# A change to a kernel

A Trainium2 kernel in Tile. Each change is traced through the code before it is run; then its result is given, and at the end why.

## The inputs

From the reference program:

~~~python
kernel_name = 'mk_adj_preln_d1_adj_256_c98efe'
def setup_inputs(seed: int = 0):
    np.random.seed(seed)
    _w = jnp.asarray
    def _rec_inputs():
        import jax
        import jax.numpy as jnp
        _gk = jax.random.key(seed)
        x = 7.22e-05 + 1 * jax.random.normal(jax.random.fold_in(_gk, 1), (32, 512, 256), jnp.float32)
        _w = (1.0 + jnp.arange(512, dtype=jnp.float32)) ** -0.5
        _w = _w / _w.mean()
        _pij = jnp.clip(0.0625 * _w[:, None] * _w[None, :], 0.0, 1.0)
        _a = jax.random.uniform(jax.random.fold_in(_gk, 2), (32, 512, 512)) < _pij
        _a = jnp.logical_or(_a, jnp.swapaxes(_a, -1, -2))
        _a = jnp.logical_or(_a, jnp.eye(512, dtype=bool))
        _af = _a.astype(jnp.float32)
        adj = _af
        return x, adj
    x, adj = _rec_inputs()
    def _L0_gnn_setup():
        import jax, jax.numpy as jnp
        import numpy as np
        from jax import lax
        DIM = 256
        EPS = 1e-05
        def _bn(h, g, b, m, v):
            scale = g / jnp.sqrt(v + EPS)
            return h * scale[None, :, None] + (b - m * scale)[None, :, None]
        def _conv1d(h, w, pad):
            return lax.conv_general_dilated(h, w, window_strides=(1,), padding=[(pad, pad)], dimension_numbers=('NCH', 'OIH', 'NCH'))
        key = jax.random.key(seed)
        ks = jax.random.split(key, 16)
        bs, n, d = (16, 2048, DIM)
        s = 0.05
        return {'x': jax.random.normal(ks[0], (bs, n, d), jnp.float32), 'mask': jnp.ones((bs, n, n), jnp.float32), 'w_se': jax.random.normal(ks[1], (3, d), jnp.float32) * s, 'b_se': jnp.zeros((3,), jnp.float32), 'conv1_w': jax.random.normal(ks[2], (d, d, 1), jnp.float32) * s, 'bn1_g': jnp.ones((d,), jnp.float32), 'bn1_b': jnp.zeros((d,), jnp.float32), 'bn1_m': jnp.zeros((d,), jnp.float32), 'bn1_v': jnp.ones((d,), jnp.float32), 'conv2_w': jax.random.normal(ks[3], (d, d, 17), jnp.float32) * s, 'bn2_g': jnp.ones((d,), jnp.float32), 'bn2_b': jnp.zeros((d,), jnp.float32), 'bn2_m': jnp.zeros((d,), jnp.float32), 'bn2_v': jnp.ones((d,), jnp.float32), 'w_msg': jax.random.normal(ks[4], (d, d), jnp.float32) * s, 'b_msg': jnp.zeros((d,), jnp.float32), 'w_ih': jax.random.normal(ks[5], (3 * d, 2 * d), jnp.float32) * s, 'b_ih': jnp.zeros((3 * d,), jnp.float32), 'w_hh': jax.random.normal(ks[6], (3 * d, d), jnp.float32) * s, 'b_hh': jnp.zeros((3 * d,), jnp.float32)}
    _L0_gnn_all = _L0_gnn_setup()
    _L0_gnn_in = {k: v for k, v in _L0_gnn_all.items() if k in ('w_se', 'b_se', 'conv1_w', 'bn1_g', 'bn1_b', 'bn1_m', 'bn1_v', 'conv2_w', 'bn2_g', 'bn2_b', 'bn2_m', 'bn2_v', 'w_msg', 'b_msg', 'w_ih', 'b_ih', 'w_hh', 'b_hh', )}
    del _L0_gnn_all
    return {
        "x": x,
        "adj": adj,
        "L0_gnn_w_se": _L0_gnn_in["w_se"],
        "L0_gnn_b_se": _L0_gnn_in["b_se"],
        "L0_gnn_conv1_w": _L0_gnn_in["conv1_w"],
        "L0_gnn_bn1_g": _L0_gnn_in["bn1_g"],
        "L0_gnn_bn1_b": _L0_gnn_in["bn1_b"],
        "L0_gnn_bn1_m": _L0_gnn_in["bn1_m"],
        "L0_gnn_bn1_v": _L0_gnn_in["bn1_v"],
        "L0_gnn_conv2_w": _L0_gnn_in["conv2_w"],
        "L0_gnn_bn2_g": _L0_gnn_in["bn2_g"],
        "L0_gnn_bn2_b": _L0_gnn_in["bn2_b"],
        "L0_gnn_bn2_m": _L0_gnn_in["bn2_m"],
        "L0_gnn_bn2_v": _L0_gnn_in["bn2_v"],
        "L0_gnn_w_msg": _L0_gnn_in["w_msg"],
        "L0_gnn_b_msg": _L0_gnn_in["b_msg"],
        "L0_gnn_w_ih": _L0_gnn_in["w_ih"],
        "L0_gnn_b_ih": _L0_gnn_in["b_ih"],
        "L0_gnn_w_hh": _L0_gnn_in["w_hh"],
        "L0_gnn_b_hh": _L0_gnn_in["b_hh"],
    }
~~~

## The kernel

This version passes the check below. Parts that the changes do not touch are left out, as marked.

~~~python
from contextlib import ExitStack
import concourse.bass as bass
import concourse.tile as tile
from concourse import mybir
from concourse.masks import make_identity
from concourse._compat import with_exitstack
F32 = mybir.dt.float32
BF16 = mybir.dt.bfloat16
AF = mybir.ActivationFunctionType
ALU = mybir.AluOpType
PSUM = bass.MemoryType.PSUM
P = 128
EPS = 1e-5
# ... lines 14 to 16 left out
    ("bn1_g", 2), ("bn2_g", 2), ("bn1_b", 2), ("bn2_b", 2),
    ("bn1_m", 2), ("bn2_m", 2), ("bn1_v", 2), ("bn2_v", 2),
    ("b_ih", 6), ("b_hh", 6),
]
_COL = {}
_NCOL = 0
for _n, _w in _VECS:
    _COL[_n] = _NCOL
    _NCOL += _w
from itertools import islice
# ... lines 27 to 33 stand in the diff
TURNED = 8
LEAD = 9
LONE = 6
HALF = 256
ORDER = (3, 0, 4, 2, 1)
GSCALE = (0.5, -0.5, -1.0 / 6.0, 1.0 / 6.0, 1.0)
@with_exitstack
def kernel_body(
    ctx: ExitStack,
# ... lines 43 to 55 left out
):
    nc = tc.nc
    B, N, D = x.shape
    NT = N // P
    ND = D // P
    NH, NZ, RV = ND * UG, 2 * ND * UG, ND * (UG + 1)
    def sizes(g):
        nu = STARTS[g + 1] - STARTS[g]
# ... lines 64 to 79 left out
    def met(name, r):
        for k, end in MADE.get(name, {}).items():
# ... lines 82 to 85 left out
    def done(*tiles):
        at = 0.0
        for a in tiles:
            for k, end in met(a.tensor.name, region(a)):
                if k[4]:
                    at = max(at, end + HAND)
        return at
    def after(who, outs, ins):
        at = 0.0
        for a in ins:
            for k, end in met(a.tensor.name, region(a)):
                if k[4]:
                    at = max(at, end if k[5] == who else end + HAND)
        for a in outs:
            at = max(at, BORN.get(a.tensor.name, 0.0))
            for k, end in met(a.tensor.name, region(a)):
                if k[5] != who:
                    at = max(at, end + HAND)
        return at
    def note(who, outs, ins, end):
        for a in ins:
            MADE.setdefault(a.tensor.name, {})[(*region(a), False, who)] = end
        for a in outs:
            r, known = region(a), MADE.setdefault(a.tensor.name, {})
            for k, _ in list(met(a.tensor.name, r)):
                if r[0] <= k[0] and k[1] <= r[1] and r[2] <= k[2] and k[3] <= r[3]:
                    del known[k]
            known[(*r, True, who)] = end
    class Pool:
        def __init__(self, pool, bufs, on_dram=False, on_psum=False):
            self.pool, self.bufs, self.rings = pool, bufs, {}
            self.on_dram, self.on_psum = on_dram, on_psum
            self.made, self.born = [], 0.0
        def tile(self, shape, dtype, **more):
            t = self.pool.tile(shape, dtype, **more)
            self.made.append(t.tensor.name)
            BORN[t.tensor.name] = self.born
            if self.on_psum:
                ON_PSUM.add(t.tensor.name)
            if self.on_dram:
                ON_DRAM.add(t.tensor.name)
            elif "name" in more:
                ring = self.rings.setdefault(more["name"], [])
                n = more.get("bufs", self.bufs)
                if len(ring) >= n:
                    BORN[t.tensor.name] = released(ring[-n]) + HAND
                ring.append(t.tensor.name)
            return t
        def over(self):
            return max(map(released, self.made)) + HAND
        def free(self, name, bufs=None):
            ring, n = self.rings.get(name, []), bufs or self.bufs
            return released(ring[-n]) + HAND if len(ring) >= n else 0.0
    ON_DRAM, ON_PSUM = set(), set()
    def pool_of(where, name, bufs, **more):
        pool = where.enter_context(tc.tile_pool(name=name, bufs=bufs, **more))
        return Pool(pool, bufs, more.get("space") == bass.MemoryType.DRAM, more.get("space") == PSUM)
    const = pool_of(ctx, "const", 1)
    front = pool_of(ctx, "front", 2)
# ... lines 145 to 158 left out
    class Engine:
        def __init__(self, name, engine, fixed, each, tail):
            self.name, self.engine, self.free = name, engine, 0.9
            self.fixed, self.each, self.tail = fixed, each, tail
        def dma_start(self, dst, src, **more):
            run = 4 * min(dst.ap[-1][1], src.ap[-1][1])
            name = "P" if self.name == "POOL" else "H"
            lanes = LANES.setdefault(name, [0.0] * 8)
            at = max(self.free, after("DMA", [dst], [src]), lanes[0])
            if name == "P":
                issue = (1.56 if more else 0.66) if run < 512 else 0.78 if run == 1024 else 0.55
# ... lines 170 to 173 left out
            flow = (self.free + (2.6 if name == "P" else 1.85), 4 * elements(dst) * dst.shape[0] / rate)
# ... lines 175 to 180 left out
                if (arrives, cost) == flow:
                    break
            lanes.pop(0)
            lanes.append(end)
            end += 1.0
            note("DMA", [dst], [src], end)
            self.engine.dma_start(dst, src, **more)
            return end
        def __getattr__(self, op):
# ... lines 190 to 196 stand in the diff
                if self.name == "ACT" and len(some) > 1 and some[1].tensor.name not in ON_PSUM:
                    fixed += 0.025
# ... lines 199 to 205 stand in the diff
    pool, sp = Engine("POOL", nc.gpsimd, 1.1, 0.0003, 0.0), Engine("SP", nc.sync, 0.0, 0.0, 0.0)
    narrow = False
    def on_pe(out, ins, took):
        nonlocal now
        now = max(now, after("PE", [out], ins)) + took
        more = 0.15 if took < 0.1 and elements(out) > P else 0.0
        note("PE", [out], ins, now + 0.163 + more)
    def matmul(ps, lhsT, rhs, **more):
        nonlocal narrow
# ... lines 215 to 217 left out
        nc.tensor.matmul(ps, lhsT, rhs, **more)
# ... lines 219 to 246 left out
    def store_at(t, dst, src):
        todo = [lambda: pool.dma_start(dst, src)]
# ... lines 249 to 256 left out
    XS, HT, HB, HR, HR_AT, HG, XN, XR = {}, {}, {}, {}, {}, {}, {}, {}
    NORMS, NORM_AT, HTS = {}, {}, []
    scaled = set()
    HD = {b: dram.tile([P, ND, N], F32, name=f"hd{b}") for b in range(B)}
    XD_ = {b: dram.tile([N, D], F32, name=f"xd{b}") for b in range(TURNED, B)}
    CD = {b: dram.tile([P, ND, N], F32, name=f"cd{b}") for b in range(B)}
    ND_ = {(b, d): dram.tile([P, N], F32, name=f"nd{b}_{d}") for b in range(B) for d in range(ND)}
    begun = told = 0
    def fetch(b, xs=None):
        if xs is None:
            pool_ = prep if b % 2 and b < TURNED else front
            xs = pool_.tile([P, NT, D], F32, name="x_sb" if pool_ is front else "x_odd", bufs=1)
        XS[b] = xs
        step = NT // 2 if b == 0 else NT
        for c in range(0, NT, step):
# ... lines 272 to 274 left out
    def load(b, xs=None):
        if b not in XS:
            fetch(b, xs)
        NORMS[b] = norm(b)
        NORM_AT[b] = done(XS[b])
    def row_free():
        return len(HTS) < 2 or not (HTS[-2] in HR or HTS[-2] is None and turning)
# ... lines 282 to 284 left out
    def load_row(b):
        if b not in HR and row_free():
            HTS.append(b)
            settle_stores()
            HR[b] = front.tile([P, ND, N], F32, name="hT", bufs=2)
            sp.dma_start(HR[b], HD[b])
            HR_AT[b] = done(HR[b])
    def load_graph(b):
        if b < B and b not in HG and begun > b:
            settle_stores()
            HG[b] = front.tile([P, ND, N], F32, name="hTg", bufs=1)
            sp.dma_start(HG[b], HD[b])
    def load_gates(b):
# ... lines 298 to 300 left out
        HB[b] = late.tile([P, ND, N], F32, name="hTb", bufs=2)
        sp.dma_start(HB[b], HD[b])
        HB_AT[b] = done(HB[b])
    def load_conv(b):
        if b < B and b not in XC and evacuated.get(b, 1e9) <= now:
            XC[b] = late.tile([P, ND, N], F32, name="xconv", bufs=2)
            sp.dma_start(XC[b], CD[b])
            XC_AT[b] = done(XC[b])
    def residual(b):
        if b not in XC or b in RES or now < max(XC_AT.get(b, 1e9), HB_AT.get(b, 1e9)):
            return
        dve.tensor_tensor(XC[b], XC[b], HB[b], op=ALU.add)
# ... lines 313 to 317 left out
    def load_sums(b):
        if b < B and b not in XN:
            settle_stores()
            XN[b] = late.tile([P, ND, N], F32, name="xnb", bufs=2)
            for d in range(ND):
                sp.dma_start(XN[b][:, d, :], ND_[b, d])
            XN_AT[b] = done(XN[b])
# ... lines 325 to 330 left out
    w1 = const.tile([P, ND, D], F32, name="w1")
    sp.dma_start(w1, conv1_w)
    wraw = prep.tile([P, ND, 2, 3, 3, D], F32, name="wraw")
    pool.memset(wraw[:, :, 0, 0, 0, :], 0.0)
    wflat = wraw.rearrange("p i a b c o -> p i (a b c) o")
    wmsg = const.tile([P, ND, D + 3], F32, name="wmsg")
    bmsg = const.tile([P, D + 3], F32, name="bmsg")
    ident = const.tile([P, P], F32, name="ident")
    make_identity(nc, ident)
    identb = const.tile([P, P], BF16, name="identb")
# ... lines 341 to 350 stand in the diff
        rsqrt(rs, vec[:, _COL["bn1_v"] : _COL["bn1_v"] + 2 * ND])
        return rs
    def bn_affine(rs):
        g, bb, m = (vec[:, _COL[f"bn1_{k}"] : _COL[f"bn1_{k}"] + 2 * ND] for k in "gbm")
        sc = const.tile([P, 2 * ND], F32, name="bn_scale")
        sh = const.tile([P, 2 * ND], F32, name="bn_shift")
        dve.tensor_tensor(sc, g, rs, op=ALU.mult)
        t = const.tile([P, 2 * ND], F32, name="bn_t")
        dve.tensor_tensor(t, m, sc, op=ALU.mult)
# ... lines 360 to 364 left out
    def zeros(g):
        at = input_of(g)
        for b in range(B + 1):
            v = U * b - STARTS[g]
# ... lines 369 to 373 left out
    class Graphs:
        def __init__(self):
            self.masks, self.asked = {}, 0
            self.right = front.tile([P, N], F32, name="right", bufs=1)
            halves = self.right.bitcast(BF16)
            self.augr = halves[:, :N].rearrange("p (c r k) -> p c r k", c=NT, r=4)
            self.rightb = halves[:, N:]
            self.augl = front.tile([P, NT, 32], BF16, name="augl", bufs=1)
            pool.memset(self.augr, 0.0)
            pool.memset(self.augl, 0.5)
            self.left = front.tile([P, P], BF16, name="left", bufs=1)
        def ask(self, more):
            for k in range(self.asked, min(self.asked + more, NT * B)):
                b, c = k // NT, k % NT
                m = self.masks[b, c] = front.tile([P, N], F32, name="m_sb", bufs=4)
                rows = adj[b].rearrange("(k i) m -> i k m", i=32)
                if b < TURNED:
                    sp.dma_start(m, adj[b, c * P : (c + 1) * P, :])
                for g in range(P // 32 if b >= TURNED else 0):
                    at = c * P + 32 * g
                    sp.dma_start(
                        m[32 * g : 32 * g + 32, :].rearrange("i (k j) -> i k j", j=32),
                        rows[:, :, at : at + 32],
# ... lines 397 to 402 stand in the diff
        mv = front.tile([P, NT, 2], F32, name="mv")
# ... lines 404 to 410 stand in the diff
                rsqrt(rstd[:, c + 1 - step : c + 1], mv[:, c + 1 - step : c + 1, 1])
            if c % 2:
# ... lines 413 to 424 stand in the diff
                        xs[:, c, :], xs[:, c, :], rstd[:, c : c + 1], shift[:, c : c + 1],
                        op0=ALU.mult, op1=ALU.add,
                    )
                    yield max(act.free, dve.free) + LAG
                    continue
                act.activation(
                    xs[:, c, :], xs[:, c, :], AF.Identity if b < TURNED else AF.Relu,
                    bias=shift[:, c : c + 1], scale=rstd[:, c : c + 1],
                )
                if c % 2 and c < NT - 1:
                    yield act.free + LAG if b != 1 else 0.0
    def norm_some(b):
        if now < NORM_AT[b] or b in scaled and act.free > now + BUSY:
            return False
        NORM_AT[b] = next(NORMS[b], NORM_AT[b])
        if NORMS[b].gi_frame is None:
# ... lines 441 to 443 left out
    def norm_t(b, d):
        xn = XS[b]
        if d == 0:
            settle_stores()
            HT[b] = front.tile([P, ND, N], F32, name="hT", bufs=2)
        ps = bank()
        for c in range(NT):
            turn(ps[:, c * P : (c + 1) * P], xn[:, c, d * P : (d + 1) * P])
        act.activation(HT[b][:, d, :], ps, AF.Relu)
        if d == ND - 1:
            XS.pop(b)
            if b < DIRECT:
                HG[b] = HT[b]
            store_at(act.free + 0.4, HD[b], HT[b])
    def conv1(g, b, o):
        hT = HT[b] if g == 0 else HR[b]
        v0, at = U * b - STARTS[g], input_of(g)
# ... lines 461 to 473 left out
        for q, v, k, n in parts:
            src = bass.AP(ps.tensor, ps.offset + n - n0, [ps.ap[0], (1, LEAD), (Q, k)])
            act.activation(
                at[:, q, o, v0 + v : v0 + v + k], src, AF.Relu,
                bias=bn1_sh[:, o : o + 1], scale=bn1_sc[:, o : o + 1],
            )
        if last == U:
            act.activation(
                at[:, LEAD : LEAD + N - Q * full, o, v0 + full], ps[:, Q * full - n0 : n1 - n0],
                AF.Relu, bias=bn1_sh[:, o : o + 1], scale=bn1_sc[:, o : o + 1],
            )
    def fives(src, n, rv, new, again=None):
        flat = src.rearrange("p q e -> p (q e)")
        def get(k, some=n):
            return src[:, k : k + 3 * some - 2 : 3, :]
        def sub(dst, a, b):
            if n == 2 and a > 2:
                dve.tensor_tensor(dst, over(a), get(b) if b < 3 else over(b), op=ALU.subtract)
                return
            some = n if a < 3 else n - 1
            dve.tensor_tensor(dst[:, :some, :], get(a, some), get(b, some), op=ALU.subtract)
            if a > 2:
                at = [src[:, 3 * n - 3 + b, :], flat[:, (b - 3) * rv + 1 : (b - 2) * rv + 1]]
                dve.tensor_tensor(
                    dst[:, some, :], flat[:, (a - 3) * rv + 1 : (a - 2) * rv + 1], at[b > 2],
# ... lines 499 to 503 left out
        def less2(dst, a, b):
            dve.scalar_tensor_tensor(dst, a, -2.0, b, op0=ALU.mult, op1=ALU.add)
# ... lines 506 to 529 left out
    def fives_alone(src, n, rv, t):
        flat = src.rearrange("p q e -> p (q e)")
        def each(op, ks):
            for m, some in ((slice(0, n - 1), None), (n - 1, flat)):
                def part(k):
                    if k is None:
                        return t[:, m, :]
                    if some is None or k < 3:
                        return src[:, k : k + 3 * n - 5 : 3, :] if some is None else src[:, 3 * n - 3 + k, :]
                    return flat[:, (k - 3) * rv + 1 : (k - 2) * rv + 1]
                op(t[:, m, :], *[part(k) for k in ks])
        def whole(op, ks):
            op(t, *[t if k is None else src[:, k : k + 3 * n - 2 : 3, :] for k in ks])
        def minus(a, b):
            op = lambda dst, x, y: dve.tensor_tensor(dst, x, y, op=ALU.subtract)
            (each if max(k for k in (a, b) if k is not None) > 2 else whole)(op, (a, b))
        def times(by):
            op = lambda dst, x, y: dve.scalar_tensor_tensor(dst, x, by, y, op0=ALU.mult, op1=ALU.add)
            def run(a, b):
                (each if max(k for k in (a, b) if k is not None) > 2 else whole)(op, (a, b))
# ... lines 550 to 560 left out
    def phases(name, n, rv, bufs):
        t = cv.tile([P, n * RV], F32, name=name, bufs=bufs)
        return t[:, : n * rv].rearrange("p (q e) -> p q e", e=rv)
    def x1_of(where, rv):
        t = where.tile([P, 6 * RV], F32, name="x1", bufs=1)
        return t[:, : 6 * rv].rearrange("p (q e) -> p q e", e=rv)
    def operands(g):
        rv = sizes(g)[3]
        h = h1[:, : Q * rv].rearrange("p (q e) -> p q e", q=Q)
        if g == 0:
            more = iter([cv, prep] * 2)
            firsts = fives(h, 6, rv, lambda: x1_of(next(more), rv), again=True)
        else:
            firsts = fives_alone(h, 6, rv, x1_of(cv, rv))
        for x1 in firsts:
            yield None
            if x1 is not None:
                yield from fives(x1, 2, rv, lambda: phases("x2", 2, rv, 6))
# ... lines 579 to 586 left out
    WD = [dram.tile([P, 3, ND, D], F32, name=f"wd{n}") for n in range(25)]
    def taps_of(src, new, inplace, parts):
# ... lines 589 to 591 left out
        for s in parts:
            dve.scalar_tensor_tensor(t[:, s], get(1, s), 2.0, get(0, s), op0=ALU.mult, op1=ALU.add)
            dve.scalar_tensor_tensor(t[:, s], get(2, s), 4.0, t[:, s], op0=ALU.mult, op1=ALU.add)
# ... lines 595 to 599 left out
        for s in parts:
            dve.tensor_tensor(t[:, s], get(0, s), get(1, s), op=ALU.subtract)
            dve.tensor_tensor(t[:, s], t[:, s], get(2, s), op=ALU.add)
# ... lines 603 to 605 left out
        for s in parts:
            dve.scalar_tensor_tensor(u[:, s], get(1, s), 2.0, t[:, s], op0=ALU.mult, op1=ALU.add)
# ... lines 608 to 614 left out
    def new_w():
        nonlocal taken
        taken += 1
        return cv.tile([P, ND, D], F32, name="w", bufs=RING)
    def store_w(dst, src):
        later(act.free + 0.3, lambda: pool.dma_start(dst, src))
    def store_sum(dst, a, b):
        def first():
            end = pool.dma_start(dst, a)
            later(end + 4.0, lambda: pool.dma_start(dst, b, accum_op=ALU.add))
        later(act.free + 0.3, first)
    def weights_first():
        nonlocal copies
        outer = taps_of(
            wraw.rearrange("p i a b c o -> p (i a) b c o"),
            lambda: prep.tile([P, 2 * ND, 3, D], F32, name="g", bufs=1),
            True, (slice(0, ND), slice(ND, 2 * ND)),
        )
        yield done(wraw) - 2.0
        for j1 in ORDER:
            g = next(outer)
            while g is None:
                yield 0.0
                g = next(outer)
            inner = taps_of(
                g, lambda: prep.tile([P, 2 * ND, D], F32, name="gg", bufs=2),
                False, (slice(0, 2 * ND),),
            )
            for j2 in ORDER:
                gg = next(inner)
                while gg is None:
# ... lines 646 to 652 left out
                for k in range(2):
                    half = gg.rearrange("p (i a) o -> p i a o", a=2)[:, :, k, :]
                    act.activation(w[k], half, AF.Copy, scale=GSCALE[j1] * GSCALE[j2])
# ... lines 656 to 661 left out
    def weights_again():
        for m in range(25, 25 * NG):
# ... lines 664 to 670 left out
            W_AT.append(done(*(w.values() if isinstance(w, dict) else [w])))
    again = weights_again()
    def load_weights(done):
        while len(WS) >= 25 and taken < done + RING and next(again, 0) is None:
# ... lines 675 to 684 left out
    def summed(g):
# ... lines 686 to 688 left out
        def columns(name, **more):
            return cv.tile([P, NZ], F32, name=name, **more)[:, :nz]
        def add(dst, a, b, op=ALU.add):
            SUMS.append((sums_at, lambda: dve.tensor_tensor(dst, a, b, op=op)))
        def onto(f, z, op=ALU.add):
# ... lines 694 to 696 left out
        def more(dst, a, k, b, op=ALU.add):
            SUMS.append((
                sums_at, lambda: dve.scalar_tensor_tensor(dst, a, k, b, op0=ALU.mult, op1=op)
            ))
        def both(dst, ps):
            nonlocal bank_at, sums_at
            if len(ps) == 1:
                act.activation(dst, ps[0], AF.Copy)
            else:
                for k, half in enumerate(ps):
                    n = half.shape[-1]
                    act.activation(dst[:, k * n : (k + 1) * n], half, AF.Copy)
# ... lines 709 to 711 left out
        for j1 in ORDER:
            got = yield
            sum_all(read)
            n3 = columns("n", bufs=2)
# ... lines 716 to 722 left out
            add(z[:, 0, :], z[:, 0, :], n3)
            got = yield
            both(z[:, 2, :], got)
            more(z[:, 2, :], n3, 4.0, z[:, 2, :])
            got = yield
            n2 = columns("n", bufs=2)
# ... lines 729 to 732 left out
            add(n2, n1, n2, ALU.subtract)
            more(n1, n1, 2.0, n2, ALU.subtract)
            add(zends, zends, n1[:, None, :].to_broadcast([P, 2, nz]))
            more(z[:, 1, :], n3, 2.0, n2)
            read = summed_to + len(SUMS)
            if j1 == 3:
                def first(z=z):
                    nonlocal y
                    y = cv.tile([P, 9 * NZ], F32, name="y")[:, : 9 * nz].rearrange("p (e f n) -> p e f n", e=3, f=3)
                    for f in range(3):
                        later(dve.free + 0.1, lambda f=f: act.activation(
                            y[:, :, f], z, AF.Copy, scale=float(1 << f)
# ... lines 745 to 748 left out
            else:
                for f in range(3):
                    onto(f, z, ALU.subtract if (f, j1) == (1, 2) else ALU.add)
        SUMS.append((sums_at, lambda: EVAC.extend(
            (dve.free + 0.3, y, g, b, o) for b in batches(g) for o in range(ND)
# ... lines 754 to 756 left out
    def batches(g):
        return range(STARTS[g] // U, (STARTS[g + 1] - 1) // U + 1)
    def evacuate():
# ... lines 760 to 764 left out
        v0 = U * b - STARTS[g]
# ... lines 766 to 768 left out
        if g == 0 and b < 2:
            if o == 0:
                XC[b] = late.tile([P, ND, N], F32, name="xconv", bufs=2)
            full = N // Q
            for dst, src in (
                (XC[b][:, o, : Q * full].rearrange("p (u h k) -> p k h u", h=2, k=9), ys[:, :, :, c : c + full]),
                (XC[b][:, o, Q * full :], ys[:, : N - Q * full, 0, c + full]),
            ):
                act.activation(
                    dst, src, AF.Identity, bias=bn2_sh[:, o : o + 1], scale=bn2_sc[:, o : o + 1]
# ... lines 779 to 782 left out
        part = late.tile([P, Q * U], F32, name="part", bufs=2)[:, : Q * (last - first)]
        act.activation(
            part.rearrange("p (u h k) -> p k h u", h=2, k=9),
            ys[:, :, :, c : c + last - first],
            AF.Identity, bias=bn2_sh[:, o : o + 1], scale=bn2_sc[:, o : o + 1],
# ... lines 788 to 805 left out
    def all_operands():
        for g in range(NG):
            yield from operands(g)
    xs = all_operands()
    def operand_some():
# ... lines 811 to 815 left out
        got = next(xs)
        if got is not None:
# ... lines 818 to 829 left out
    def convolution():
# ... lines 831 to 844 left out
        done = None
        def hand():
            nonlocal done, in_product
            in_product = False
            if done is not None:
                got, done = done, None
                sums.send(got)
        for g in range(NG):
            sums = summed(g)
            next(sums)
            nu, nh, nz, rv = sizes(g)
            if g == 1:
                first_ctx.close()
                cps = pool_of(ctx, "cps2", 1, space=PSUM)
                pair = [cps.tile([P, N], F32, name=f"ps_c{k}") for k in range(2)]
                matmul(pair[1][:, :NH], ident, h1[:, :NH], start=True, stop=True)
                wide = True
            for n in range(25):
                at_product = m = 25 * g + n
# ... lines 864 to 871 stand in the diff
                    late_pools()
                yield lambda: len(X2) > m and len(WS) > m
                for k in (m, m + 1):
                    if 25 <= k < len(X2) and k not in XD and k % 25 != LONE:
                        XD[k] = ends(X2[k], sizes(k // 25)[3])
                        X_AT[k] = dve.free + LAG
                yield max(X_AT[m], W_AT[m], bank_at if g > 0 else 0.0)
                if exp_waits:
                    yield lambda: not exp_waits
# ... lines 881 to 898 left out
                else:
# ... lines 900 to 904 left out
                    else:
                        product(ps[0], (2, x2[:, 1, :], 0), clear=(True, False))
                        act.activation(ps[1], ps[0], AF.Copy)
# ... lines 908 to 913 left out
                done = ps if g > 0 else [ps]
# ... lines 915 to 918 left out
                if g > 0:
                    yield lambda: done is None
            hand()
    def late_pools():
# ... lines 923 to 926 left out
        whh = late.tile([P, ND, 3 * D], F32, name="whh")
        wih = late.tile([P, 2 * ND, 3 * D], F32, name="wih")
        sp.dma_start(whh, w_hh)
        sp.dma_start(wih, w_ih)
        wsum = late.tile([P, 3, 3, D], F32, name="wsum")
# ... lines 932 to 936 left out
    def weight_sums():
        for k, w in enumerate((whh, wih[:, :ND], wih[:, ND:])):
            a11, a12 = w[:, 0, :D], w[:, 1, :D]
            a21, a22 = w[:, 0, D : 2 * D], w[:, 1, D : 2 * D]
            s1, s2, s4 = (wsum[:, k, j, :] for j in range(3))
            dve.tensor_tensor(s1, a21, a22, op=ALU.add)
# ... lines 943 to 972 left out
    def messages(b, msg, c):
        ps = bank()[:, : D + 3]
        matmul_sum(ps, [(HG[b][:, i, c * P : (c + 1) * P], wmsg[:, i, :]) for i in range(ND)])
        dve.tensor_tensor(msg[:, c, : D + 3], ps, bmsg, op=ALU.add)
        if c % 2:
            m = msg[:, c - 1 : c + 1, :D]
            later(dve.free + 0.3, lambda: act.activation(m, m, AF.Relu))
    def factors(msg):
        settle_stores()
        augl, augr, v = gr.augl, gr.augr, msg[:, :, D:]
        s = v[:, :, :3]
        sq = front.tile([P, NT, 4], F32, name="sq", bufs=1)
        parts = front.tile([P, NT, 3, 4], BF16, name="parts", bufs=1)
        dve.scalar_tensor_tensor(sq[:, :, :3], s, -1.0, s, op0=ALU.mult, op1=ALU.mult)
        dve.tensor_reduce(v[:, :, 3:4], sq[:, :, :3], axis=mybir.AxisListType.X, op=ALU.add)
        dve.tensor_copy(parts[:, :, 0, :], v)
        dve.tensor_tensor(sq, v, parts[:, :, 0, :], op=ALU.subtract)
        dve.tensor_copy(parts[:, :, 1, :], sq)
        dve.tensor_tensor(parts[:, :, 2, :], sq, parts[:, :, 1, :], op=ALU.subtract)
        dve.tensor_copy(
            augl[:, :, :27].rearrange("p c (k m i) -> p c k m i", k=3, i=3),
            parts[:, :, None, :, :3].to_broadcast([P, NT, 3, 3, 3]),
        )
        dve.tensor_copy(
            augr[:, :, 0, :27].rearrange("p c (k m i) -> p c k m i", k=3, i=3),
            parts[:, :, :, None, :3].to_broadcast([P, NT, 3, 3, 3]),
# ... lines 999 to 1001 left out
        dve.tensor_copy(augr[:, :, 1:, :], augr[:, :, :1, :].to_broadcast([P, NT, 3, 32]))
    def factors_t():
# ... lines 1004 to 1006 left out
        act.activation(gr.left, ps[:, :P], AF.Copy)
        ps = bank()
        for c in range(NT):
            turn_parts(ps[:, c * P : (c + 1) * P], gr.augr[:, c].rearrange("p r k -> p (r k)"))
        act.activation(gr.rightb, ps, AF.Copy)
    def kernel_exp(at, msg):
# ... lines 1013 to 1019 left out
        for c in range(NT):
# ... lines 1021 to 1025 left out
        for c in range(NT):
            act.activation(at[:, c, :], pss[c], AF.Exp, scale=2.0, bias=msg[:, c, D + 3 :])
    def masked(b, at, c):
        if (b, c) not in gr.masks:
            gr.ask(NT * b + c + 1 - gr.asked)
        if b < TURNED:
            m, ps = gr.masks.pop((b, c)), bank()
            for k in range(NT):
                turn(ps[:, k * P : (k + 1) * P], m[:, k * P : (k + 1) * P])
            part = at[:, :, c * P : (c + 1) * P]
            dve.tensor_tensor(part, ps.rearrange("p (k n) -> p k n", k=NT), part, op=ALU.mult)
# ... lines 1037 to 1041 left out
        dve.tensor_tensor(at[:, c, :], gr.right, at[:, c, :], op=ALU.mult)
    def gather(b, msg, at, d):
        ps = bank()
        matmul_sum(ps, [(msg[:, c, d * P : (d + 1) * P], at[:, c, :]) for c in range(NT)])
        sums = gr.right if d == 0 else at[:, 0, :]
        act.activation(sums, ps, AF.Copy)
        store_at(act.free + 0.4, ND_[b, d], sums)
    XB = x.rearrange("b (k i) d -> b i k d", i=32)
    OB = out.rearrange("b (k i) d -> b i k d", i=32)
    def blocks(t, rows, o):
        for g in range(P // 32):
            at = o * P + 32 * g
            sp.dma_start(
                t[32 * g : 32 * g + 32, :].rearrange("i (k j) -> i k j", j=32),
                rows[:, :, at : at + 32],
            )
    def load_res(b, o):
        if (b, o) not in XR:
            XR[b, o] = late.tile([P, Q * U], F32, name="part", bufs=2)[:, :N]
            blocks(XR[b, o], XB[b], o)
    def begin(b):
        nonlocal begun, turning
        if b >= TURNED:
            yield lambda: b not in NORMS
            yield NORM_AT[b]
            xs = XS.pop(b)
            pool.dma_start(XD_[b].rearrange("(c p) d -> p c d", p=P), xs)
            yield done(XD_[b])
            xb = xs.rearrange("p c d -> p (c d)").rearrange("p (o n) -> p o n", o=ND)
            for o in range(ND):
                blocks(xb[:, o, :], XD_[b].rearrange("(k i) d -> i k d", i=32), o)
            yield max(done(xb), front.free("hT", 2))
# ... lines 1074 to 1076 left out
            HT[b] = front.tile([P, ND, N], F32, name="hT", bufs=2)
            turning = True
            for o in range(ND):
                dve.transpose(HT[b][:, o, :], xb[:, o, :])
# ... lines 1081 to 1083 left out
            pool.dma_start(HD[b], HT[b])
            begun, turning = b + 1, False
# ... lines 1086 to 1095 left out
        for d in range(ND):
            yield gps.free("ps_g")
            norm_t(b, d)
            if d == ND - 1:
                begun, turning = b + 1, False
# ... lines 1101 to 1103 left out
    def rows(g, b):
        nonlocal made, made_at
        for o in range(ND):
            yield gps.free("ps_g")
            conv1(g, b, o)
            if o == ND - 1 and b == batches(g)[-1]:
                made, made_at = g + 1, act.free + LAG
            yield now
        HT.pop(b, None)
# ... lines 1113 to 1142 left out
        at = front.tile([P, NT, N], F32, name="at", bufs=1)
# ... lines 1144 to 1165 left out
    def gates(b):
# ... lines 1167 to 1196 left out
        def mix_next(r, ps_n, z, o, s):
            MIXED[0] += 1
            act.activation(
                r[:, s], ps_n[:, s], AF.Tanh,
                bias=vec[:, _COL["b_ih"] + 2 * ND + o : _COL["b_ih"] + 2 * ND + o + 1],
# ... lines 1202 to 1233 left out
        def store(y, o, s):
            for g in range(P // 32):
                at = slice(32 * g, 32 * g + 32)
                dst = OB[b][:, s.start // 32 : s.stop // 32, o * P + 32 * g : o * P + 32 * g + 32]
# ... lines 1238 to 1267 left out
        def unit(o):
# ... lines 1269 to 1313 left out
            if fast:
                if o == 0:
                    if b == FIRST_FAST:
                        weight_sums()
                    if RES.get(b, 1e9) > now:
                        yield from some_new(4)
# ... lines 1320 to 1332 left out
                def given(i, g):
# ... lines 1334 to 1349 left out
                def spread(ps):
                    dve.tensor_tensor(ps[:, hi], ps_z[:, lo], fifth, op=ALU.add)
                    return dve.free + LAG
                ps_r = acc.tile([P, N], F32, name="ps_acc")
                term(ps_r[:, lo], given(0, 0), part_of(0, lo), begin=True, of=(0, 1))
# ... lines 1355 to 1360 left out
                term(ps_r[:, lo], given(0, 0), part_of(0, lo), of=(2,))
# ... lines 1362 to 1364 left out
                act.activation(ps_z[:, lo], ps_r[:, lo], AF.Copy)
                copy_at = act.free + LAG
                yield now
                yield from some_new(4 if o == 0 else 2)
# ... lines 1369 to 1374 left out
                term(ps_r[:, lo], given(1, 0), part_of(1, lo))
# ... lines 1376 to 1378 left out
                act.activation(fifth, ps_r[:, hi], AF.Copy)
# ... lines 1380 to 1382 left out
                if o == 0 and MIXED[0] == MIXED[1]:
                    ps_h = acc.tile([P, N], F32, name="ps_acc")
                    yield from hidden(ps_h, 0)
                    yield from hidden(ps_h, 1)
                yield from some_new(4)
                yield r_at
                term(ps_z[:, lo], given(0, 1), summed_t(1))
# ... lines 1390 to 1396 left out
                if ps_h is None:
# ... lines 1398 to 1402 left out
                    yield from hidden(ps_h, 0)
                    yield from hidden(ps_h, 1)
# ... lines 1405 to 1409 left out
                term(ps_z[:, lo], given(1, 1), summed_t(3), end=True)
# ... lines 1411 to 1432 left out
            elif NEW:
                yield from some_new(4)
            if not fast:
                ps_r = acc.tile([P, N], F32, name="ps_acc")
                ps_h = None
                yield from products(ps_r, o, 0, (0,), of=(0, 2))
                if o == 0:
                    ps_h = acc.tile([P, N], F32, name="ps_acc")
                    yield from products(ps_h, o, 2, (0,), lambda: hidden_half(ps_h))
# ... lines 1442 to 1444 left out
                yield from products(ps_r, o, 0, (1, 2), reset, (0, 2))
                if ps_h is None and not is_last(o):
                    ps_h = acc.tile([P, N], F32, name="ps_acc")
                    yield from products(ps_h, o, 2, (0,), lambda: hidden_half(ps_h))
                if ps_h is not None:
# ... lines 1450 to 1465 left out
                yield from products(ps_z, o, 1, (0, 1, 2), update)
            if o == 0:
                load_gates(b + 1)
            if not is_last(o):
                reset_hidden()
                yield hidden_at
                yield from products(
# ... lines 1473 to 1485 left out
        for o in range(ND):
            yield from unit(o)
    turn_of = 0
    def sum_some():
        if not SUMS:
            return False
        if EVAC if SUMS[0][0] is None else SUMS[0][0] > max(now, dve.free) + 0.1:
# ... lines 1493 to 1495 left out
    def norm_ahead():
        for b in list(NORMS)[:2]:
            if begun > 0 and (b < G or told >= b - 4) and norm_some(b):
                return True
        return False
    def background():
# ... lines 1502 to 1506 left out
        for n, some in sorted(first, key=lambda e: e[0]):
            if n < near and some():
# ... lines 1509 to 1528 left out
            pass
    def all_graphs():
        for b in range(B):
            yield from graph(b)
    def all_begins():
        for b in range(G, B):
            yield lambda: b in XS and not rows_wait
            yield from begin(b)
    rows_wait = turning = False
    def all_rows():
# ... lines 1539 to 1547 stand in the diff
                    freed >= g - 1 and begun > b and not turning and at_product >= 25 * g - 4
                    and (b in HR or row_free())
                )
                if b == batches(g)[0]:
                    zeros(g)
                rows_wait = True
                yield front.free("hT", 2) - 0.5
                yield lambda: row_in(b)
                if b + 1 in batches(g) and b + 1 < begun:
                    later(max(now + 2.5, front.free("hT", 2) - 0.5), lambda b=b: load_row(b + 1))
                yield HR_AT[b]
                yield from rows(g, b)
                del HR[b]
                rows_wait = b + 1 in HR
    def all_gates():
        yield lambda: late is not None
        for b in range(B):
            yield from gates(b)
    streams = {
        "rows": (all_rows(), 1e9, -2.0),
# ... lines 1568 to 1573 left out
    clock = {name: at for name, (_, _, at) in streams.items()}
# ... lines 1575 to 1615 left out
    now = max(5.0, done(ident))
# ... lines 1617 to 1624 left out
    for _ in range(NT // 2):
# ... lines 1626 to 1628 left out
    dve.tensor_tensor(
        brz, vec[:, _COL["b_ih"] : _COL["b_ih"] + 2 * ND], vec[:, _COL["b_hh"] : _COL["b_hh"] + 2 * ND],
        op=ALU.add,
    )
    dve.tensor_scalar(brz, brz, 0.5, None, op0=ALU.mult)
    bn = const.tile([P, ND], F32, name="bn")
    dve.tensor_scalar(
        bn, vec[:, _COL["b_hh"] + 2 * ND : _COL["b_hh"] + 3 * ND], 0.5, None, op0=ALU.mult
# ... lines 1637 to 1639 left out
    for b in (2, 3):
        at = (b - 2) * NT * D
        load(b, spare[:, at : at + NT * D].rearrange("p (c d) -> p c d", d=D))
    sp.dma_start(wmsg[:, :, :D], w_msg)
    sp.dma_start(wmsg[:, :, D:], w_se)
    sp.dma_start(bmsg[:, :D], b_msg.to_broadcast([P, D]))
    sp.dma_start(bmsg[:, D:], b_se.rearrange("k o -> o k").to_broadcast([P, 3]))
# ... lines 1647 to 1650 left out
    while streams:
        names = [k for k in streams if hold[k] is None or hold[k]()]
# ... lines 1653 to 1670 left out
        if got is None:
# ... lines 1672 to 1678 left out
        elif got is not None:
# ... lines 1680 to 1687 left out
def kernel(**inputs):
# ... lines 1689 to 1691 left out
    from concourse import mybir as _mybir
    from concourse.bass_utils import run_bass_kernel_spmd as _run
    given = {k: _np.asarray(v) for k, v in inputs.items()}
    par = {k[len(_L):]: v for k, v in given.items() if k.startswith(_L)}
    sent = {
        "x": given["x"],
        "adj": given["adj"],
# ... lines 1699 to 1710 left out
    for name, a in sent.items():
# ... lines 1712 to 1720 left out
~~~

## The check

Each version is built for the chip and then run in the instruction-level simulator with its race detector on. The run must end, and the outputs must be finite and agree with the reference within bounds. A version can fail by a data race, a semaphore race, a deadlock, NaN or inf, wrong values, a read of memory that it has not written, or a refusal by the build. The simulator fills memory that was never written with NaN and refuses most reads of bytes that still belong to an earlier tile. Tile gives a tile its slot at its first write; tiles of one tag take their slots in the order in which the code first writes them, while other ready work may be reordered; a deadlock over slots is found when the kernel is built.

## Change 1, to the kernel above

~~~diff
--- before.py
+++ after.py
@@ -27,7 +27,7 @@
 G = 4
 U = 29
 Q = 18
-STARTS = (0, 87, 228, 368, 508, 648, 788, 928)
+STARTS = (0, 116, 252, 388, 523, 658, 793, 928)
 NG = len(STARTS) - 1
 UG = max(j - i for i, j in zip(STARTS, STARTS[1:]))
 PER = (STARTS[-1] - STARTS[1]) / (NG - 1) / U
@@ -190,7 +190,8 @@
             def issue(*tiles, **more):
                 some = [t for t in tiles if hasattr(t, "ap")]
                 given = [v for k, v in more.items() if k in ("bias", "scale") and hasattr(v, "ap")]
-                at = max(self.free, after(self.name, some[:1], some[1:] + given))
+                outs = some[:1] + [v for k, v in more.items() if k == "accum_out"]
+                at = max(self.free, after(self.name, outs, some[1:] + given))
                 wide = some[0].ap[-1][0] > 8 and self.name == "ACT"
                 each = self.each * (1.95 if wide else 1.0)
                 fixed = 0.04 if op == "memset" else self.fixed
@@ -199,7 +200,8 @@
                 if len(some) > 1 and some[0].dtype == some[1].dtype == BF16:
                     each = 0.3 * each
                 self.free = at + fixed + each * max(elements(t) for t in some) + 0.1 * len(given)
-                note(self.name, some[:1], some[1:] + given, self.free + self.tail)
+                self.free += 0.2 * (len(outs) - 1)
+                note(self.name, outs, some[1:] + given, self.free + self.tail)
                 getattr(self.engine, op)(*tiles, **more)
             return issue
     dve, act = Engine("DVE", nc.vector, 0.066, 0.00106, 0.115), Engine("ACT", nc.scalar, 0.05, 0.00087, 0.12)
@@ -341,10 +343,13 @@
     dve.tensor_copy(identb, ident)
     mhalf = const.tile([P, 4], F32, name="mhalf")
     pool.memset(mhalf, -0.5)
-    def rsqrt(dst, var):
+    def rsqrt(dst, var, scale=None):
         n = dst.shape[-1]
         t = front.tile([P, 4], F32, name="veps")
-        dve.tensor_scalar(t[:, :n], var, EPS, None, op0=ALU.add)
+        if scale is None:
+            dve.tensor_scalar(t[:, :n], var, EPS, None, op0=ALU.add)
+        else:
+            dve.tensor_scalar(t[:, :n], var, scale, EPS, op0=ALU.mult, op1=ALU.add)
         pool.tensor_tensor(dst, t[:, :n], mhalf[:, :n], op=ALU.pow)
     def bn_scales():
         rs = const.tile([P, 2 * ND], F32, name="bn_rs")
@@ -397,6 +402,7 @@
                     )
                 self.asked = k + 1
     gr = Graphs()
+    unread = front.tile([P, D], F32, name="unread", bufs=1)
     def norm(b):
         xs = XS[b]
         st = front.tile([P, NT, 6], F32, name="st")
@@ -404,7 +410,26 @@
         rstd = front.tile([P, NT], F32, name="rstd")
         shift = front.tile([P, NT], F32, name="shift")
         step = NT // 2 if b == 0 else NT
-        for c in range(NT):
+        by_act = G <= b
+        if by_act:
+            sq = unread
+            less, sums = mv[:, :, 0], st[:, :, 0]
+            for c in range(NT):
+                act.activation(sq, xs[:, c, :], AF.Copy, accum_out=sums[:, c : c + 1])
+                yield act.free if c % 2 else 0.0
+            dve.tensor_scalar(less, sums, -1.0 / D, None, op0=ALU.mult)
+            yield dve.free + 0.2
+            for c in range(NT):
+                act.activation(
+                    sq, xs[:, c, :], AF.Square, bias=mv[:, c, 0:1], accum_out=mv[:, c, 1:2]
+                )
+                yield act.free if c % 2 else 0.0
+            rsqrt(rstd, mv[:, :, 1], 1.0 / D)
+            yield done(rstd) + 0.3
+            dve.tensor_tensor(shift, less, rstd, op=ALU.mult)
+            scaled.add(b)
+            yield dve.free + 0.2
+        for c in range(0 if by_act else NT):
             dve.bn_stats(st[:, c, :], xs[:, c, :])
             dve.bn_aggr(mv[:, c, :], st[:, c, :])
             if (c + 1) % step == 0:
@@ -413,12 +438,13 @@
                 yield done(rstd) + 0.3 if c == NT - 1 and b != 1 else 0.0
         for c0 in range(0, NT, step):
             k = slice(c0, c0 + step)
-            dve.scalar_tensor_tensor(
-                shift[:, k], mv[:, k, 0], -1.0, rstd[:, k], op0=ALU.mult, op1=ALU.mult
-            )
-            if b != 1:
-                scaled.add(b)
-            yield dve.free + 0.2 if b != 1 else 0.0
+            if not by_act:
+                dve.scalar_tensor_tensor(
+                    shift[:, k], mv[:, k, 0], -1.0, rstd[:, k], op0=ALU.mult, op1=ALU.mult
+                )
+                if b != 1:
+                    scaled.add(b)
+                yield dve.free + 0.2 if b != 1 else 0.0
             for c in range(c0, c0 + step):
                 if b == 0 and c % 2:
                     dve.tensor_scalar(
@@ -864,8 +890,6 @@
                 if n == 6:
                     yield lambda: not EVAC
                 load_weights(W_BASE[m] if m < len(W_BASE) else taken)
-                if m == 4:
-                    yield lambda: begun >= G
                 if m == 24:
                     yield lambda: len(WS) >= 25
                 if late is None and len(WS) >= 25 and len(X2) >= 25 and begun >= TURNED and gathered >= DIRECT and prep.over() <= now + 1.0:
@@ -1539,9 +1563,8 @@
         nonlocal rows_wait
         for b in range(G):
             yield from begin(b)
-            if b in batches(0):
-                yield done(HT[b])
-                yield from rows(0, b)
+            yield done(HT[b])
+            yield from rows(0, b)
         for g in range(1, NG):
             for b in batches(g):
                 yield lambda: (
~~~

### Trace

1. The hunks in order.
 - `STARTS` becomes `(0, 116, 252, 388, 523, 658, 793, 928)`; it drives `UG`, `NH`, `NZ`, `RV`, `PER` and `batches`.
 - `issue` adds `accum_out` to the modelled outputs, and 0.2 to the modelled time.
 - `rsqrt` gains a `scale`.
 - `unread` is a new `front` tile, 1 KiB per partition.
 - `norm` gets an ACT path for `b >= 4`, using `st`, `mv`, `rstd`, `shift`.
 - The old `shift` step is put under `not by_act`.
 - The `m == 4` wait on `begun >= G` goes.
 - `all_rows` runs `rows(0, b)` for every `b < 4`.

2. Sizes. The group widths are 116, 136, 136, 135, 135, 135, 135, summing to 928 = 32 * 29. `UG` falls from 141 to 136, `NH` from 282 to 272, `NZ` from 564 to 544 and `RV` from 284 to 274. Group 0 keeps one accumulator (`[ps]`), so its `nz` matters: 4 * 116 = 464 fp32 = 1856 bytes, inside one 2 KiB bank. The widest later group has 544 columns, split into halves of 272. The line `matmul(pair[1][:, :NH], ident, h1[:, :NH], ...)` has 272 columns in a 512-column tile. All fit.

3. Space. `unread` adds 1024 bytes. Among the visible `cv` tiles, `y` shrinks by 9 * 20 * 4 = 720 bytes, six `x2` buffers by 80 each (480), `x1` by 240, and two `n` columns by 160, which is 1600. Growth is net negative where those are open. `prep` shrinks as well through its own `x1`.

4. Batches at the edges. Group 0: `range(0, 115 // 29 + 1)` = 0..3, exactly `range(G)`, so dropping `if b in batches(0)` excludes nothing. Group 1 is 116//29 = 4 to 251//29 = 8. The boundary 116 is a batch boundary, as 87 was; the halo column at v = 116 belongs to batch 4, and `zeros` walks `range(B + 1)` with `v = U * b - STARTS[g]`, reaching b = 4 with v = 116. Its exact writes are left out.

5. The thinnest split is 523 = 18 * 29 + 1. Group 3 owns one column of batch 18 and needs column 1 as halo. In `conv1` the printed pattern is `[ps.ap[0], (1, LEAD), (Q, k)]`, with k any positive count. Column 0 holds only q >= 9 because of `LEAD`, so the low phases get k = 1 and the high ones up to 2. `evacuate` makes `part[:, :Q * 1]`, and its rearrange with u = 1 has the same 18 values as `ys[:, :, :, c : c + 1]`. Group 4 then takes columns 1 to 28. No printed line needs a minimum width; `parts` itself is left out.

6. Does `conv1` find its input for b = 3? It reads `HT[b] if g == 0`; `begin(3)` creates `HT[3]` through `norm_t`, and `rows` pops it only at the end. Group 1 no longer contains batch 3, so `HR[3]` is not asked for. `made` becomes 1 after b = 3, since `batches(0)[-1]` is 3. The removed wait at m = 4 demanded `begun >= 4`; group 0's operands now need batch 3's rows, which follow `begin(3)`. The visible dependence stands without the wait.

7. Can `hT` rotate too soon? There are two slots. `all_begins` starts at b = 4 independently of `all_rows`, so `HT[4]` may take the slot of `HT[2]`, whose readers are already emitted. Were `HT[5]` emitted before `rows(0, 3)`, the PE reads issued later would still hold the slot of `HT[3]`, and `HT[5]` would need the other slot. For that, batches 4 and 5 must both be normalised, and batch 4 turned, before the two short `conv1` calls that `rows(0, 3)` makes after `done(HT[3])`. The new ACT norm of batch 5 takes eight passes before its scaling. The gating in `begin` is partly left out. The question remains a small residual.

8. Progress of later groups. Group 1 now needs `begun > 8`, hence batch 8's norm, hence `told >= 4`. Graphs 0 to 3 depend on `HG` and masks, and `gather` stores to DRAM; nothing printed makes them wait for a group 1 product. Batch 18 for group 3 needs `told >= 14`, the same kind of dependence. `late_pools` asks for `begun >= TURNED` (8), below the new need. No cycle appears in the printed lines.

9. The ACT statistics, b = 4, c = 0: `act.activation(sq, xs[:, 0, :], AF.Copy, accum_out=sums[:, 0:1])`. `sq` is [128, 256], matching `xs[:, c, :]`. The sum lands in `st[:, 0, 0]`; c = 3 lands in `st[:, 3, 0]`. The Trainium skill's ScalarE activation tables page says the accumulator output adds the fp32 results along the free dim, which is the row sum. All four are written before `less = sums * (-1/256)`, which fills `mv[:, :, 0]` with the negative mean. The other entries of `st` stay unwritten and are never read on this path.

10. Next `AF.Square` with `bias=mv[:, c, 0:1]` forms (x - mean)^2 and puts its sum into `mv[:, c, 1:2]`. `rsqrt(rstd, mv[:, :, 1], 1.0 / D)` computes sum/256 + 1e-5, then power -0.5 on Pool from SBUF. `n` = 4 fits `veps` and `mhalf`. `shift = less * rstd` is -mean * rstd, equal to the old product with -1. Later activations apply `rstd` as scale and `shift` as bias. The formula agrees.

11. Is a carried accumulator or stale byte possible? Each row has its own destination, so a plain write gives the right value. Whether successive instructions restart the sum is not stated by the Trainium skill in those words; its per-partition sum is described per instruction. Operands are legal: SBUF fp32, [P, 1] pointer bias.

12. Ordering around the new instructions. `unread` is written by ACT alone, even with two norms interleaved, and nobody reads it. The DVE read of `sums` follows ACT, the ACT bias follows DVE, and Pool's `rstd` precedes the DVE product; these are ordinary tile dependencies, for which Tile makes semaphores. The `issue` edit changes only the model; `accum_out` still passes through `**more` to the engine.

13. Slots of `st`, `mv`, `rstd`, `shift`. Two buffers each, and `norm_ahead` advances only `list(NORMS)[:2]`. From batch 8 on, `x_sb` with `bufs=1` allows one norm at a time; for 4 to 7, `x_sb` and `x_odd` allow two. `range(0 if by_act else NT)` skips the old statistics, and `not by_act` prevents a second write of `shift`. Every reader has its writer.

14. Weighing. No certain fault was met. The likeliest unseen failure is a slot deadlock through the altered emission order of `hT`, then an effect of the one-column split in left-out code. The riskiest new access is the `accum_out` into `mv[:, c, 1:2]`, read by `rsqrt`; it is closed by the loop writing all four columns before `rsqrt(rstd, mv[:, :, 1], 1.0 / D)`. A pass is the forecast.

Verdict before the run: it passes the check (chance of passing: 75 in 100).

### Result

The version passed the check.

## Why change 1 passed

A near version deadlocked:

~~~text
DeadlockException: Deadlock detected!
Tile sq_out_1238 (needed by I-1239, InstActivation from kernel.py::205) is waiting for a slot of tag 'sq_out' (without tag= or offset=, a tile's tag is its name) of pool 'front' (bufs=1); all of that tag's slots are held by sq_out_1165.
Tile m_sb_1460 (needed by I-1461, InstDMACopy from kernel.py::187) is waiting for a slot of tag 'm_sb' (without tag= or offset=, a tile's tag is its name) of pool 'front' (bufs=4); all of that tag's slots are held by m_sb_1179, m_sb_1204, m_sb_1222, m_sb_1257.
If the tiles on a line above must be live at the same time, raise bufs= for their tag or give some of them another tag.
[cut]
~~~

From that version to this one:

~~~diff
--- before.py
+++ after.py
@@ -403,4 +403,5 @@
                 self.asked = k + 1
     gr = Graphs()
+    unread = front.tile([P, D], F32, name="unread", bufs=1)
     def norm(b):
         xs = XS[b]
@@ -412,5 +413,5 @@
         by_act = G <= b
         if by_act:
-            sq = front.tile([P, D], F32, name="sq_out", bufs=1)
+            sq = unread
             less, sums = mv[:, :, 0], st[:, :, 0]
             for c in range(NT):
~~~

The easiest place to break is the scratch output of the new ACT statistics. `norm` is a generator, and `norm_ahead` steps `list(NORMS)[:2]`, so two norms can be half done at once; `x_sb` and `x_odd` supply batches 4 to 7 with two inputs. Each norm writes `sq` four times under `AF.Copy` and four times under `AF.Square`, with yields between.

In the near version each norm made its own `sq_out` with `bufs=1`. The message has InstActivation I-1239 needing sq_out_1238 while sq_out_1165 holds the only slot. Likely a second norm began while the first still had ACT writes to emit: the slot frees only after those writes, and they come behind the waiting one. The batches are not named. The m_sb_1460 line is likely a consequence, since the differing lines touch no mask.

Here `unread = front.tile([P, D], F32, name="unread", bufs=1)` is made once before `norm`, and `sq = unread` reuses it. No second tile asks for the slot, and the bytes are written by ACT only and read by nobody; the kept results go to separate columns through `accum_out`. The deciding rule comes from the message: a tile of a full tag waits for its holder's slot.

On a chip. No chip run of this version is shown, and a pass in the simulator leaves that open.

The trace in hindsight. The forecast was right. Step 12 decided it: `unread` is "written by ACT alone, even with two norms interleaved, and nobody reads it". It did not say that a tile per norm would deadlock on a slot; step 13 counted slots only for `st`, `mv`, `rstd` and `shift`.

In step 7, "whose readers are already emitted" was a guess: `HG[b] = HT[b]` for `b < DIRECT` adds readers in `messages`, and the value of `DIRECT` is not printed. Steps 4, 5 and 7 also leaned on left-out lines. The pass settles, for the simulator, the `hT` rotation, the one-column split at 523 and whether the accumulator restarts per instruction.

To carry over. When a generator that can run twice at once gains a scratch tile held across yields, count the live instances against `bufs` of its tag. A write-only scratch tile made once outside the generator has no second instance to wait for a slot.
